# A change to a kernel

A Trainium2 kernel in raw Bass. Each change is traced through the code before it is run; then its result is given, and at the end why.

## The inputs

From the reference program:

~~~python
kernel_name = 'mk_hybrid_d1_jaxref_r8_a42d21'
~~~

The reference program's inputs, by name, type and shape:

~~~text
L0_attn_a_u: float32 [16, 256, 128]
L0_attn_a_W_in: float32 [548, 128]
L0_attn_a_conv_w: float32 [288, 1, 4]
L0_attn_a_conv_b: float32 [288]
L0_attn_a_dt_bias: float32 [4]
L0_attn_a_A_log: float32 [4]
L0_attn_a_D: float32 [4]
L0_attn_a_norm_w: float32 [256]
L0_attn_a_W_out: float32 [128, 256]
L0_attn_b_Win: float32 [512, 128]
L0_attn_b_A_log: float32 [256, 16]
L0_attn_b_WB: float32 [16, 128]
L0_attn_b_WC: float32 [16, 128]
L0_attn_b_Wdt: float32 [256, 128]
L0_attn_b_bdt: float32 [256]
L0_attn_b_dt_bias: float32 [256]
L0_attn_b_gamma: float32 [256]
L0_attn_b_beta: float32 [256]
L0_attn_b_Wout: float32 [128, 256]
L0_ffn_wqkv: float32 [2, 128, 1536]
L0_ffn_q_scale: float32 [2, 64]
L0_ffn_k_scale: float32 [2, 64]
L0_ffn_wo: float32 [2, 512, 128]
L0_ffn_ln_g: float32 [2, 128]
L0_ffn_ln_b: float32 [2, 128]
L0_ffn_w1: float32 [2, 128, 682]
L0_ffn_b1: float32 [2, 682]
L0_ffn_w2: float32 [2, 341, 128]
L0_ffn_b2: float32 [2, 128]
~~~

## The kernel

This version passes the check below. Parts that the changes do not touch are left out, as marked.

~~~python
import numpy as np
import concourse.bass as bass
from concourse import mybir
from contextlib import ExitStack
D, SEQ, BATCH = 128, 256, 16
NT = 2 * SEQ
PAIRS = BATCH // 2
NTOK = BATCH * SEQ
HEADS, DH, WINDOW, DEPTH = 8, 64, 64, 2
INNER = HEADS * DH
HID = 341
HID_TILES = [(0, 128), (128, 128), (256, HID - 256)]
# ... lines 13 to 23 left out
    at, out = 0, {}
# ... lines 25 to 28 left out
FIRST, N_FIRST = layout([
# ... lines 30 to 39 left out
BF, N_BF = layout([("ident16", 128), ("band", 256), ("causal", 384), ("sel", 32 * 128)])
def program(nc, x_in, first_in, rest_in, bf_in, out):
# ... lines 42 to 44 left out
    with ctx:
        def sb(name, shape, dt=f32):
            return ctx.enter_context(nc.sbuf_tensor(name, shape, dt))
        def sem(name):
            return ctx.enter_context(nc.semaphore(name))
        X = sb("X", [128, NTOK])
        first = sb("first", [128, N_FIRST])
        rest = sb("rest", [128, N_REST])
        tabs16 = sb("tabs16", [128, N_BF], bf16)
# ... lines 54 to 56 left out
        def W(name, a=0, b=None, p0=0, p=128):
            at, n = REST[name]
            return rest[p0:p, at + a:at + (n if b is None else b)]
# ... lines 60 to 76 left out
        psum = ctx.enter_context(nc.psum_tensor("psum", [128, 8, 512], f32))
        bank = [psum[:, k, :] for k in range(8)]
        STAT = bank[7]
# ... lines 80 to 83 left out
        CEN2 = sb("CEN2", [128, NT])
        LSQ2 = sb("LSQ2", [128, NT])
# ... lines 86 to 100 left out
        out_bias_b = sb("out_bias_b", [128, 1])
        tab = sb("tab", [128, DEPTH, 2, 4, DH])
# ... lines 103 to 108 stand in the diff
        pre_ps = sem("pre_ps")
        pre_b = sem("pre_b")
        ZS = shared("ssd", [128, 2, NT])
        Y = shared("ssd", [128, 2, NT])
        YS = shared("ssd", [128, 2, NT])
        used["mamba"] = used["ssd"]
        ZA = [ZS, shared("ssd", [128, 2, NT])]
        XA = [shared("ssd", [128, 2, NT]) for _ in range(2)]
        BA = [shared("ssd", [NS, NT]) for _ in range(2)]
        CA = [shared("ssd", [NS, NT]) for _ in range(2)]
        sp = sb("sp", [128, 8, 16])
        adt = sb("adt", [128, 2, 16])
        SEG_BANK, Y_BANK, CB_BANK, X_BANK = (bank[0], bank[1]), (bank[2], bank[3]), bank[4], (bank[6], bank[5])
        win_bc = shared("ssd", [128, 48])
        BCT = shared("ssd", [48, 2, SEQ])
        CBM = shared("ssd", [128, 2, 384])
        XN = shared("ssd", [128, 2, SEQ + CONV - 1])
# ... lines 126 to 144 left out
        a_lm = sem("a_lm")
        a_mm = sem("a_mm")
# ... lines 147 to 157 left out
        R = shared("layers", [128, NTOK])
        QKT = [shared("layers", [128, 8, NT]) for _ in range(2)]
        VT = [shared("layers", [128, 6, INNER]) for _ in range(2)]
        OT = [shared("layers", [128, 4, NT]) for _ in range(2)]
        HA = [sb(f"HA{k}", [128, NT]) for k in range(2)]
# ... lines 163 to 175 left out
        GE = shared("layers", [128, 3, NT])
        S_BANK, P_BANK, O_BANK = (bank[0], bank[1]), bank[2], bank[0][:, 256:512]
# ... lines 178 to 198 left out
        f_h = sem("f_h")
        f_pj = sem("f_pj")
# ... lines 201 to 210 left out
        f_vp = sem("f_vp")
        f_v = sem("f_v")
        f_vm = (sem("f_vm0"), sem("f_vm1"))
        class Norm:
            def __init__(self, tag):
                (self.ready, self.mean, self.cen, self.sq, self.var, self.log, self.rs, self.out) = (
                    sem(f"{tag}_{x}") for x in ("ready", "mean", "cen", "sq", "var", "log", "rs", "out"))
        inner, outer = Norm("fi"), Norm("fo")
# ... lines 219 to 221 left out
        AV = shared("mamba", [128, 2, NT])
        WV = shared("mamba", [128, 2, NT])
        LV = shared("mamba", [128, 2, NT])
        PV = shared("mamba", [128, 2, NT])
        U = [shared("mamba", [128, 2, NT]) for _ in range(2)]
        LD = [shared("mamba", [128, 2, NT]) for _ in range(2)]
        BR = shared("mamba", [96, NT])
        BS = [sb(f"BS{k}", [96, NT], bf16) for k in range(2)]
        RG = shared("mamba", [128, DEEP, NT])
        AB = shared("mamba", [128, DEEP, NT])
        WU = shared("mamba", [128, DEEP, NT])
        HS = shared("mamba", [128, DEEP, NT])
        CS = shared("mamba", [128, 2, NT])
        PC = shared("mamba", [128, DEEP, NT])
# ... lines 236 to 241 stand in the diff
        m_rg = sem("m_rg")
        m_ab = sem("m_ab")
# ... lines 244 to 271 left out
        m_g = sem("m_g")
# ... lines 273 to 284 left out
        class Slot:
            def __init__(self, eng, ph, i, j, last=None):
                self.eng, self.ph, self.i, self.j = eng, ph, i, j
                last = j if last is None else last
                self.looped = not isinstance(i, int)
                self.post = 1 <= j and last <= SLOTS
                self.pre = -1 <= j and last <= SLOTS - 2
                self.ahead = last + 2 < SLOTS
                self.outer = last + 2 < PAIRS
                self.last = last
            def has(self, m):
                return 0 <= self.j + m and self.last + m < SLOTS
            def side(self, m=0):
                return (self.j + m) % 2
            def layer(self, m):
                assert (self.j + m) // PAIRS == (self.last + m) // PAIRS
                return (self.j + m) // PAIRS
            def tokens(self, m):
                at = (self.j + m) % PAIRS * NT
                return bass.ds(self.i * (2 * NT) + at, NT) if self.looped else slice(at, at + NT)
            def wait_ge(self, semaphore, per, n, slot=0):
                self.count(semaphore, 2 * per, per * (SLOTS * self.ph + self.j + slot) + n)
            def wait_pair(self, semaphore, slot):
                self.count(semaphore, 2, PAIRS * self.ph + (self.j + slot) % PAIRS + 1)
            def count(self, semaphore, per_turn, const):
                if not self.looped:
                    if const > 0:
                        self.eng.wait_ge(semaphore, const)
                else:
                    assert const > 0
                    self.eng.wait_ge(semaphore, self.i * per_turn + const)
            def heads(self, g):
                m, g = g // 8, g % 8
                return (m, g) if self.has(m) else None
# ... lines 319 to 331 left out
        class Turn:
# ... lines 333 to 341 left out
            def wait_ge(self, semaphore, per, n, pair=0):
                const = per * (self.j + pair) + n
                if self.looped:
                    assert const > 0
                    self.eng.wait_ge(semaphore, self.i * (2 * per) + const)
                elif const > 0:
                    self.eng.wait_ge(semaphore, const)
            def tokens(self, m):
                at = (self.j + m) * NT
                return bass.ds(self.i * (2 * NT) + at, NT) if self.looped else slice(at, at + NT)
# ... lines 352 to 367 left out
        def item(k, h, behind):
            h -= behind + FIRST_ITEM
            m, h = (1, h) if h >= 0 else (0, h + 8 * SPACING)
            exists = k.pre if m else k.has(0)
            return (m, h // SPACING) if exists and h % SPACING == 0 else None
# ... lines 373 to 380 stand in the diff
                k.wait_ge(f_v, 4, 2 * b + 2, slot=1)
                sp_.dma_start(v[0:64, 4 + b, :], v[64:128, 2 * b, :]).then_inc(f_vm[b], 16)
                sp_.dma_start(v[64:128, 4 + b, :], v[0:64, 2 * b + 1, :]).then_inc(f_vm[b], 16)
            def sp_slot(k):
# ... lines 385 to 387 left out
                if k.ph and k.post and k.layer(-1) == DEPTH - 1:
                    k.wait_pair(f_x, -1)
                    sp_.dma_start(out[:, k.tokens(-1)], X[:, k.tokens(-1)]).then_inc(out_done, 16)
            for ph in range(2):
                passes(sp_, ph, sp_slot)
# ... lines 393 to 399 stand in the diff
                if t.ahead:
                    t.wait_ge(ln_cen, 1, 1, pair=2)
                    nc.gpsimd.tensor_tensor(LSQ[:, :], CEN[:, :], CEN[:, :], ALU.mult).then_inc(ln_sq, 1)
            def decays(t):
                t.wait_ge(a_adt, 1, 1)
                for q in range(8):
                    b, h = divmod(q, SSD_HEADS)
                    t.wait_ge(a_seg, 8, q - 1)
                    a = adt[:, t.j % 2, :].rearrange("p (b t h) -> p b t h", b=2, t=2)[:, b, :, h:h + 1]
                    nc.gpsimd.tensor_tensor(AM[:, q % 2, 0:2, :], F("strict").rearrange("p (t s) -> p t s", t=2),
# ... lines 410 to 417 stand in the diff
            def scaled(k, m, n):
                k.wait_ge(f_rope, 8, n + 1, slot=m)
# ... lines 420 to 429 left out
            def square_centred(wait, norm, centred, square):
                wait(norm.cen)
                nc.gpsimd.tensor_tensor(square, centred, centred, ALU.mult).then_inc(norm.sq, 1)
            def pool_slot(k):
# ... lines 434 to 437 left out
                for g in range(8):
                    if item(k, 4 * g, 2):
                        rotated(k, *item(k, 4 * g, 2))
                    if k.heads(g + 1):
                        proportions(k, *k.heads(g + 1))
                    if item(k, 4 * g, 2):
                        scaled(k, *item(k, 4 * g, 2))
                    if k.outer and g == 0:
                        square_centred(outer_at, outer, CEN2[:, :], LSQ2[:, :])
                    if k.post and g == 2:
# ... lines 448 to 456 stand in the diff
            def odd_times_c(t, s):
                k = 2 * s + 1
# ... lines 459 to 469 left out
            def pool_turn(t):
                for k in range(STEPS):
                    if t.states:
                        if k >= 2:
                            weighted_input(t, k)
# ... lines 475 to 481 stand in the diff
                        t.wait_ge(m_ln, 1, 1, pair=1)
# ... lines 483 to 499 left out
            pool.wait_ge(m_g, 2 * PAIRS)
            layers_pool(1)
# ... lines 502 to 508 stand in the diff
                seg = SEG_BANK[q % 2]
# ... lines 510 to 515 left out
            def c_times_b(t, b):
# ... lines 517 to 519 left out
                mm(CB_BANK[:, 0:256], ba[:, SEQ * b:SEQ * b + 128], ca[:, SEQ * b:SEQ * b + SEQ], start=True, stop=True)
                mm(CB_BANK[:, 256:384], ba[:, SEQ * b + 128:SEQ * b + SEQ], ca[:, SEQ * b + 128:SEQ * b + SEQ],
                   start=True, stop=True).then_inc(a_cb, 1)
            def heads_out(t, p):
                b, h = divmod(2 * p, SSD_HEADS)
# ... lines 525 to 528 left out
                both = [(Y_BANK[h // 2][64 * r:64 * r + 64, SEQ * b:SEQ * b + SEQ],
# ... lines 530 to 534 left out
            def a_pe_norm(t, h):
                if h == 11:
# ... lines 537 to 542 stand in the diff
                    mm(STAT, F("mean128"), LSQ[:, :], start=True, stop=True).then_inc(ln_var, 1)
            def a_pe_beginning(t, h):
                if h == 2:
                    t.wait_ge(ln_out, 1, 1, pair=1)
                    t.wait_ge(a_xt, 4, 4)
                    for tt in range(4):
                        b, tile = divmod(tt, 2)
                        last = mm(X_BANK[1][:, 4 * tt:4 * tt + 4], XN[:, b, 3 + 128 * tile:131 + 128 * tile],
                                  F("a_win", 544, 548), start=True, stop=True)
                    last.then_inc(a_dt, 1)
                    mm(X_BANK[0], F("a_win", 256, 384), XN[:, :, 3:3 + SEQ], start=True, stop=True).then_inc(a_z, 1)
                elif h == 4:
                    t.wait_ge(a_spd, 2, 1, pair=1)
                    mm(X_BANK[1], F("a_win", 384, 512), XN[:, :, 3:3 + SEQ], start=True, stop=True).then_inc(a_z, 1)
                elif h == 8:
                    t.wait_ge(a_cx, 8, 4, pair=1)
                    mm(X_BANK[0][0:48, :], win_bc[:, :], XN[:, :, 3:3 + SEQ], start=True, stop=True).then_inc(a_z, 1)
                    t.wait_ge(a_cx, 8, 8, pair=1)
                    mm(X_BANK[1], F("a_win", 0, 128), XN[:, :, 3:3 + SEQ], start=True, stop=True).then_inc(a_z, 1)
                elif h == 11:
                    t.wait_ge(a_cv, 4, 4, pair=1)
                    mm(X_BANK[0], F("a_win", 128, 256), XN[:, :, 3:3 + SEQ], start=True, stop=True).then_inc(a_z, 1)
                elif h in (14, 15):
                    part = h - 14
                    t.wait_ge(a_act, 6, 5 + part, pair=1)
                    for tt in (2 * part, 2 * part + 1):
                        for k in range(2):
                            at = 256 * (tt % 2) + 128 * k
                            last = nc.tensor.transpose(X_BANK[1 - part][:, at:at + 128],
                                                       XA[(t.j + 1) % 2][:, k, 128 * tt:128 * tt + 128], F("ident"))
                    last.then_inc(a_xtp, 1)
            def a_pe_ending(t, h):
                if h in (4, 5):
# ... lines 576 to 579 left out
                    last = mm(t.stat, F("mean256"), YS[:, half, :], start=half == 0, stop=half == 1)
                    if half:
                        last.then_inc(a_ms, 1)
                elif h in (8, 9):
# ... lines 584 to 586 left out
                    last = mm(t.stat, F("a_wout", 128 * half, 128 * half + 128), Y[:, half, :], start=half == 0, stop=half == 1)
                    if half:
                        last.then_inc(a_out, 1)
            def a_pe_turn(t):
                for h in range(16):
# ... lines 592 to 600 left out
                        a_pe_ending(t, h)
                    if t.after:
# ... lines 603 to 608 stand in the diff
                        heads_out(t, h // 4 - 1)
                if t.states:
                    heads_out(t, 3)
            def wait_scores(k, m, g):
                b, j = divmod(g, 4)
# ... lines 614 to 616 left out
            def scores(k, m, g):
                b, j = divmod(g, 4)
                q, key = QKT[k.side(m)][:, j, :], QKT[k.side(m)][:, 4 + j, :]
                halves = [(S_BANK[r], slice(64 * r, 64 * r + 64)) for r in range(2)]
                first_key = SEQ * b
                for tile in range(2):
                    cols = slice(128 * tile, 128 * tile + 128)
                    for window in range(2):
                        at = first_key + 128 * tile + 64 * window
                        seen = first_key + (64 + 64 * window if tile else 0)
                        for s, rows in halves:
                            last = mm(s[64 * window:64 * window + 64, cols], q[rows, at:at + 64], key[rows, seen:seen + 128],
                                      start=True, stop=True)
                            if tile and window:
                                last.then_inc(f_sim, 1)
            def flip(k, m, g):
                k.wait_ge(f_rp, 8, g + 1, slot=m)
                k.wait_ge(f_pta, 8, g, slot=m)
                for r in range(2):
                    for tile in range(2):
                        at = 256 * r + 128 * tile
                        last = nc.tensor.transpose(P_BANK[:, at:at + 128],
                                                   P[:, 2 * (g % 2) + r, 128 * tile:128 * tile + 128], F("ident"))
                last.then_inc(f_ptp, 1)
            def weigh(k, m, g, following):
# ... lines 642 to 653 left out
                for r, (o, head, pt) in enumerate(halves):
                    if r and following:
                        wait_scores(k, *following)
                    last = mm(o[:, 192:256], v[:, 2 * b + 1, head], pt[:, 192:256], start=True, stop=True)
                last.then_inc(f_pv, 1)
            def out_projection(k, half):
# ... lines 660 to 664 left out
                for j in (2 * half, 2 * half + 1):
                    last = mm(STAT, W(f"wo{l}", 128 * j, 128 * j + 128), OT[k.side(-1)][:, j, :], start=j == 0, stop=j == 3)
# ... lines 667 to 674 left out
            def hidden(k, half, m, done):
                at, size = HID_TILES[m]
# ... lines 677 to 696 left out
            def down_projection(k, m):
                size = HID_TILES[m][1]
                k.wait_ge(f_ga, 3, max(m, 1) + 1, slot=-1)
                last = mm(STAT, W(f"w2{k.layer(-1)}", 128 * m, 128 * m + 128, p=size), GE[0:size, m, :],
# ... lines 701 to 703 left out
            def outer_mean(k, stat=STAT):
                if k.j > -2:
                    k.wait_pair(outer.log, 1)
                k.wait_ge(f_r2, 1, 1, slot=-2)
                mm(stat, F("mean128"), X[:, k.tokens(2)], start=True, stop=True).then_inc(outer.mean, 1)
            def outer_var(k, stat=STAT):
                k.wait_pair(outer.sq, 2)
                mm(stat, F("mean128"), LSQ2[:, :], start=True, stop=True).then_inc(outer.var, 1)
            def project(k, m, n):
                tt, part = divmod(n, 2)
                if n == 0:
                    k.wait_ge(f_h, 1, 1, slot=m)
                k.wait_ge(f_prod, 8, n - 1, slot=m)
                mm(QK_BANK[n % 2], HA[k.side(m)][:, 128 * tt:128 * tt + 128],
                   W(f"wqkv{k.layer(m)}", INNER * part, INNER * part + INNER), start=True, stop=True).then_inc(f_pj, 1)
            def project_v(k, tt):
                k.wait_ge(f_h, 1, 1, slot=1)
# ... lines 721 to 726 left out
                mm(V_BANK, HA[k.side(1)][:, 128 * tt:128 * tt + 128], W(f"wqkv{k.layer(1)}", 2 * INNER, 3 * INNER),
                   start=True, stop=True).then_inc(f_vp, 1)
            def to_features(k, m, n):
                part = n % 2
                k.wait_ge(f_qk, 8, n + 1, slot=m)
                k.wait_ge(f_qkt, 8, n, slot=m)
                for c in range(4):
                    last = nc.tensor.transpose(T_BANK[:, 128 * c:128 * c + 128],
                                               CQ[:, part, 128 * c:128 * c + 128], F("ident"))
                last.then_inc(f_xp, 1)
# ... lines 737 to 760 stand in the diff
                    if h in at:
                        pe_ending(Turn(pe, 0, PAIRS), at[h])
                else:
                    at = {5: 4, 6: 5, 13: 8, 14: 9}
                    if h in at:
                        a_pe_ending(Turn(pe, 0, PAIRS), at[h])
# ... lines 767 to 772 stand in the diff
                    outer_var(k)
                if k.post:
# ... lines 775 to 789 left out
                    elif h == 29:
                        for m in range(3):
# ... lines 792 to 799 stand in the diff
                for g in range(8):
                    if k.heads(g - 1):
# ... lines 802 to 806 left out
                    if k.j == -1 and g == 6:
                        pe.wait_ge(m_x if k.ph else a_x, PAIRS)
# ... lines 809 to 832 left out
            def half_sum(stat, k, weight, source, done):
                last = mm(stat, weight(k), source[:, k, :], start=k == 0, stop=k == 1)
# ... lines 835 to 880 left out
            def accumulate(t, k):
                t.wait_ge(m_pco if k % 2 else m_pce, NS, k // 2 + 1)
                if k < 2:
                    t.wait_ge(m_g, 2, k + 1, pair=-1)
# ... lines 885 to 887 left out
            def pe_turn(t):
                if t.states:
                    spread_c(t, 1)
                for k in range(STEPS):
# ... lines 892 to 900 left out
                    if t.final and k == 1:
                        t.wait_ge(m_zs, 2, 2)
                        outer_mean(Slot(pe, 1, 0, -2), SIDE)
                    if t.final and k == 7:
                        outer_var(Slot(pe, 1, 0, -2), SIDE)
# ... lines 906 to 909 left out
                    spread_c(t, 0, pair=1)
                    spread_b(t, 1, pair=1)
# ... lines 912 to 917 stand in the diff
        @block.scalar
        def _(act):
# ... lines 920 to 926 stand in the diff
                if h == 2:
                    for half in range(2):
                        t.wait_ge(a_yg, 2, half + 1, pair=-1)
                        A(YS[:, half, :], Y[:, half, :], ACT.Square).then_inc(a_ysq, 1)
# ... lines 931 to 941 left out
            def a_act_beginning(t, h):
                side = (t.j + 1) % 2
# ... lines 944 to 951 left out
                elif h == 12:
                    for k in range(2):
                        t.wait_ge(a_cx, 8, 4 * k + 4, pair=1)
                        A(XA[side][:, k, :], XA[side][:, k, :], ACT.Silu, bias=F("a_convb", k, k + 1)).then_inc(a_act, 1)
# ... lines 956 to 960 left out
                    for k in range(2):
                        t.wait_ge(a_z, 5, k + 4, pair=1)
                        A(ZA[side][:, k, :], X_BANK[1 - k], ACT.Silu).then_inc(a_act, 1)
                    nc.scalar.preload_act_table_set(EXP_LN)
            def a_act_turn(t):
                for h in range(16):
# ... lines 967 to 972 left out
                        a_act_ending(t, h)
                    if t.after:
# ... lines 975 to 981 stand in the diff
                k.wait_ge(f_nb, 16, 2 * g + r + 1, slot=m)
                A(p[:, 0:128], p[:, 0:128], ACT.Exp, bias=NB[:, s, r, 0:1], scale=-1.0, accum_out=LS[:, s, r, 0:1])
                A(p[:, 128:256], p[:, 128:256], ACT.Exp, bias=NB[:, s, r, 1:2], scale=-1.0,
                  accum_out=LS[:, s, r, 1:2]).then_inc(f_exp, 1)
            def flipped(k, m, g):
                k.wait_ge(f_pv, 8, g - 1, slot=m)
                k.wait_ge(f_ptp, 8, g + 1, slot=m)
                A(PT[:, g % 2, :], P_BANK, ACT.Copy).then_inc(f_pta, 1)
            def inverse_root(norm, wait, variance, root):
# ... lines 991 to 993 left out
                A(root, root, ACT.Exp, scale=-0.5).then_inc(norm.rs, 1)
            def gelus(k):
                for m, (at, size) in enumerate(HID_TILES):
                    k.wait_ge(f_g, 3, m + 1, slot=-1)
                    A(GE[0:size, m, :], HID_BANK[1][m][0:size, :], ACT.Gelu,
                      bias=b1f[0:size, k.layer(-1), 3 + m:4 + m]).then_inc(f_ge, 1)
                nc.scalar.preload_act_table_set(EXP_LN)
            def squares(k, m, n):
                k.wait_ge(f_pj, 8, n + 1, slot=m)
                k.wait_ge(f_rope, 8, n - 1, slot=m)
                A(SQN[:, n % 2, :], QK_BANK[n % 2], ACT.Square).then_inc(f_sq, 1)
            def values(k, tt):
                k.wait_ge(f_vp, 4, tt + 1, slot=1)
                A(VT[k.side(1)][:, tt, :], V_BANK, ACT.Copy).then_inc(f_v, 1)
# ... lines 1008 to 1012 left out
            def features(k, m, n):
                tt, part = divmod(n, 2)
                k.wait_ge(f_xp, 8, n + 1, slot=m)
                A(QKT[k.side(m)][:, 4 * part:4 * part + 4, 128 * tt:128 * tt + 128],
                  T_BANK.rearrange("p (c t) -> p c t", t=128), ACT.Copy).then_inc(f_qkt, 1)
# ... lines 1018 to 1023 stand in the diff
                    if h in at:
# ... lines 1025 to 1029 left out
            def act_dense(k, h):
# ... lines 1031 to 1035 left out
                    k.wait_pair(semaphore, 2)
                if k.outer and h == 5:
# ... lines 1038 to 1045 stand in the diff
                    norms(k, *item(k, h, 3))
                if k.pre and h in (14, 30):
# ... lines 1048 to 1070 left out
            def act_ending(t, k):
                if k == 7:
                    for half in range(2):
                        t.wait_ge(m_cen, 2, half + 1, pair=-1)
                        A(YS[:, half, :], Y[:, half, :], ACT.Square).then_inc(m_sq, 1)
# ... lines 1076 to 1124 left out
            def copy_c(t, s):
                t.wait_ge(m_bc, NS, s + 1)
                t.wait_ge(m_pco, NS, s - 1)
                A(CS[:, s % 2, :], C_BANK[s % 2], ACT.Copy).then_inc(m_cs, 1)
            def act_turn(t):
                for k in range(STEPS):
# ... lines 1131 to 1148 left out
                        act_beginning(t, k)
                    if t.final and k == 10:
# ... lines 1151 to 1156 stand in the diff
            act.wait_ge(m_g, 2 * PAIRS)
            layers_act(1)
        @block.vector
        def _(dve):
            v = nc.vector
            TT, TS, STT = v.tensor_tensor, v.tensor_scalar, v.scalar_tensor_tensor
            v.memset(eps_col[:, :], EPS)
            v.memset(unscale_col[:, :], LN_UNSCALE)
            v.memset(XN[:, :, 0:CONV - 1], 0.0)
            v.memset(HA[0][:, :], 0.0)
# ... lines 1167 to 1173 stand in the diff
            TS(win_bc[:, 32:48], F("a_win", 528, 544), 1.0, None, ALU.mult)
            for k in range(2):
                last = TS(F("a_wout", 128 * k, 128 * k + 128), F("a_wout", 128 * k, 128 * k + 128),
                          F("a_normw", k, k + 1), None, ALU.mult)
            last.then_inc(pre_a, 1)
            dve.wait_ge(in_x, 16)
            dve.wait_ge(pre_a, 1)
            def a_dve_ending(t, h):
# ... lines 1182 to 1185 left out
                elif h == 1:
                    for k in range(2):
                        t.wait_ge(a_yd, 2, k + 1, pair=-1)
                        TT(Y[:, k, :], Y[:, k, :], ZA[(t.j - 1) % 2][:, k, :], ALU.mult).then_inc(a_yg, 1)
                elif h == 7:
                    t.wait_ge(a_rs, 1, 1, pair=-1)
                    for k in range(2):
                        t.wait_ge(a_yg, 2, k + 1, pair=-1)
                        TT(Y[:, k, :], Y[:, k, :], LRS2[:, :], ALU.mult).then_inc(a_yn, 1)
                elif h == 10:
                    xs = X[:, t.tokens(-1)]
                    t.wait_ge(a_out, 1, 1, pair=-1)
                    TT(xs, xs, t.stat, ALU.add).then_inc(a_x, 1)
            def conv_bc(t, taps):
                src = pair(X_BANK[0][0:48, :])
                for i in taps:
                    t.wait_ge(a_cv, 4, i, pair=1)
                    if i == 0:
                        t.wait_ge(a_act, 6, 4)
                        t.wait_ge(a_z, 5, 3, pair=1)
                        TS(BCT[:, :, :], src, F("a_convc", 3, 4, p=48), None, ALU.mult).then_inc(a_cv, 1)
                    else:
                        STT(BCT[:, :, i:], src[:, :, 0:SEQ - i], F("a_convc", 3 - i, 4 - i, p=48), BCT[:, :, i:],
                            ALU.mult, ALU.add).then_inc(a_cv, 1)
            def conv_x(t, k, taps):
                src, dst = pair(X_BANK[k]), pair(XA[(t.j + 1) % 2][:, k, :])
                for i in taps:
                    if i == 0:
                        t.wait_ge(a_z, 5, k + 1, pair=1)
                        TS(dst, src, F("a_convw", 4 * k + 3, 4 * k + 4), None, ALU.mult).then_inc(a_cx, 1)
                    else:
                        t.wait_ge(a_cx, 8, 4 * k + i, pair=1)
                        STT(dst[:, :, i:], src[:, :, 0:SEQ - i], F("a_convw", 4 * k + 3 - i, 4 * k + 4 - i), dst[:, :, i:],
                            ALU.mult, ALU.add).then_inc(a_cx, 1)
# ... lines 1220 to 1229 stand in the diff
                    t.wait_ge(a_xtp, 2, tt // 2 + 1)
                    at = 256 * (tt % 2)
                    TT(XT[t.j % 2][:, tt, :].rearrange("p (h d) -> p h d", h=SSD_HEADS),
                       X_BANK[1 - tt // 2][:, at:at + 256].rearrange("p (h d) -> p h d", h=SSD_HEADS),
                       sp[:, 7, 4 * tt:4 * tt + 4].unsqueeze(2).to_broadcast([128, SSD_HEADS, DH]), ALU.mult).then_inc(a_xt, 1)
            def a_dve_beginning(t, h):
                side = (t.j + 1) % 2
                if h == 0:
# ... lines 1238 to 1240 left out
                    TT(XN[:, :, CONV - 1:], pair(CEN), pair(LRS), ALU.mult).then_inc(ln_out, 1)
                elif h == 3:
                    t.wait_ge(a_dt, 1, 1, pair=1)
                    TT(sp[:, 0, :], X_BANK[1][:, 0:16], F("a_dtb"), ALU.add).then_inc(a_spd, 1)
# ... lines 1245 to 1324 left out
            def centre(norm, wait, src, mean, dst):
                wait(norm.mean)
                TT(dst, src, mean, ALU.subtract).then_inc(norm.cen, 1)
            def normalise(norm, wait, centred, root, dst):
                wait(norm.rs)
                wait(norm.cen)
                TT(dst, centred, root, ALU.mult).then_inc(norm.out, 1)
            def gated(k, m):
                size = HID_TILES[m][1]
                k.wait_ge(f_a, 3, m + 1, slot=-1)
                STT(GE[0:size, m, :], HID_BANK[0][m][0:size, :], b1f[0:size, k.layer(-1), m:m + 1],
                    GE[0:size, m, :], ALU.add, ALU.mult).then_inc(f_ga, 1)
            def after_feed_forward(k):
                r = R[:, k.tokens(-1)]
                k.wait_ge(f_ff, 1, 1, slot=-1)
                STT(r, STAT, W(f"b2{k.layer(-1)}"), r, ALU.add, ALU.add).then_inc(f_r2, 1)
                if k.layer(-1) == DEPTH - 1:
                    k.wait_ge(f_r2, 1, 1, slot=-1)
                    xs = X[:, k.tokens(-1)]
                    TT(xs, xs, r, ALU.add).then_inc(f_x, 1)
            def shift_ahead(k):
                if k.layer(2):
                    k.wait_ge(f_r2, 1, 1, slot=2 - PAIRS)
                else:
                    k.wait_pair(outer.out, 2)
                k.wait_ge(f_pj, 8, 8)
                k.wait_ge(f_vp, 4, 4)
                shifted(R[:, k.tokens(2)], HA[k.side(2)], f_h)
# ... lines 1353 to 1368 stand in the diff
                for t in range(2):
# ... lines 1370 to 1376 stand in the diff
            def scan_biases():
                TT(dt_bias_b[:, :], W("b_bdt"), W("b_dtb"), ALU.add)
# ... lines 1379 to 1400 stand in the diff
                k.wait_ge(f_xp, 8, n - 1, slot=m)
                x = QK_BANK[part].rearrange("p (h r d) -> p h r d", h=HEADS, r=2)
                t = tab[:, k.layer(m), tt % 2, :, :]
                TT(CQ[:, part, :].rearrange("p (h d) -> p h d", h=HEADS), QK_BANK[part].rearrange("p (h d) -> p h d", h=HEADS),
# ... lines 1405 to 1407 left out
                for r in range(2):
                    sin = t[:, 2 + part, 32 * r:32 * r + 32].unsqueeze(1).to_broadcast([128, HEADS, 32])
                    last = TT(y[:, :, r, :], x[:, :, 1 - r, :], sin, ALU.mult)
                last.then_inc(f_prod, 1)
            def sums(k, m, n):
                k.wait_ge(f_sq, 8, n + 1, slot=m)
                k.wait_ge(f_sl, 8, n - 1, slot=m)
                v.reduce_sum(SM[:, n % 2, :], SQN[:, n % 2, :].rearrange("p (h d) -> p h d", d=DH), AX.X).then_inc(f_sm, 1)
# ... lines 1416 to 1519 left out
            def dve_beginning(t, k):
# ... lines 1521 to 1551 left out
                elif k in (23, 26):
# ... lines 1553 to 1555 left out
                    TT(z, z, SIDE, ALU.mult).then_inc(m_zs, 1)
            def dve_turn(t):
                if t.states:
                    times_b(t, 0)
                for k in range(STEPS):
# ... lines 1561 to 1567 left out
                        dve_ending(t, k)
                    if t.after:
# ... lines 1570 to 1577 stand in the diff
            dve.wait_ge(m_g, 2 * PAIRS)
            layers_dve(1)
def shape_tables():
# ... lines 1581 to 1586 left out
    t = np.arange(SEQ, dtype=np.float32)
    freqs = (t[:, None] * inv_freq[None, :]).astype(np.float32).astype(np.float64)
    base = (half.astype(np.float64) + 0.4 * DH) / (1.4 * DH)
    scale = base[None, :] ** ((t.astype(np.float64) - SEQ // 2) / (WINDOW // 2))[:, None]
# ... lines 1591 to 1614 left out
    for name, (at, n) in sizes.items():
# ... lines 1616 to 1625 left out
    A = {k[10:]: a for k, a in g.items() if k.startswith("L0_attn_a_")}
# ... lines 1627 to 1661 left out
~~~

## The check

Each version is built for the chip and then run in the instruction-level simulator with its race detector on. The run must end, and the outputs must be finite and agree with the reference within bounds. A version can fail by a data race, a semaphore race, a deadlock, NaN or inf, wrong values, a read of memory that it has not written, or a refusal by the build. The simulator fills memory that was never written with NaN and refuses most reads of bytes that still belong to an earlier tile. The race detector takes semaphore waits and drains, with what follows from them, as order. Queue order serves between TensorE's matmuls and transposes, except in the row-tile case below; on another engine it does not order a compute instruction's write after an earlier compute instruction's read, whatever the distance. It also counts as data races, when nothing orders them, two engines on one PSUM bank and 32-partition quadrant, reads included; two matmuls from different row tiles of one tiling mode into one bank and quadrant; and two Pool instructions in which different Q7 cores both read or both write the same 16 partitions, the cores being counted from each operand's start partition. A wait on an engine's compute instruction covers its earlier compute instructions. Most reads of SBUF or PSUM bytes last written under another tensor's name are refused, padding included.

## Change 1, to the kernel above

~~~diff
--- before.py
+++ after.py
@@ -103,6 +103,8 @@
         b1f = sb("b1f", [128, DEPTH, 6])
         in_first = sem("in_first")
         in_x = sem("in_x")
+        in_tabs = sem("in_tabs")
+        in_xs = sem("in_xs")
         in_rest = sem("in_rest")
         pre_a = sem("pre_a")
         pre_aexp = sem("pre_aexp")
@@ -236,6 +238,7 @@
         B_BANK, C_BANK, ACC_BANK = (bank[0], bank[2]), (bank[1], bank[3]), (bank[4], bank[5])
         SIDE = bank[6]
         CLOSE = bank[1]
+        NARROW = bank[0][:, 384:512]
         STEPS = 2 * NS
         m_bb = sem("m_bb")
         m_bc = sem("m_bc")
@@ -373,8 +376,9 @@
         @block.sync
         def _(sp_):
             sp_.dma_start(first[:, :], first_in).then_inc(in_first, 16)
-            sp_.dma_start(X[:, :], x_in).then_inc(in_x, 16)
-            sp_.dma_start(tabs16[:, :], bf_in).then_inc(in_first, 16)
+            sp_.dma_start(X[:, 0:2 * NT], x_in[:, 0:2 * NT]).then_inc(in_x, 16)
+            sp_.dma_start(tabs16[:, :], bf_in).then_inc(in_tabs, 16)
+            sp_.dma_start(X[:, 2 * NT:], x_in[:, 2 * NT:]).then_inc(in_xs, 16)
             sp_.dma_start(rest[:, :], rest_in).then_inc(in_rest, 16)
             def mixed_values(k, b):
                 v = VT[k.side(1)]
@@ -393,7 +397,7 @@
             sp_.wait_ge(out_done, 16 * PAIRS)
         @block.gpsimd
         def _(pool):
-            pool.wait_ge(in_first, 32)
+            pool.wait_ge(in_first, 16)
             def pool_heads(t):
                 if t.states:
                     decays(t)
@@ -410,8 +414,6 @@
                                             a.to_broadcast([128, 2, 128]), ALU.mult)
                     nc.gpsimd.tensor_tensor(AM[:, q % 2, 2, :], F("ones"), a[:, 1, :].to_broadcast([128, 128]),
                                             ALU.mult).then_inc(a_am, 1)
-                    if t.final and q == 3:
-                        square_first(0)
             def rotated(k, m, n):
                 k.wait_ge(f_prod, 8, n + 1, slot=m)
                 nc.gpsimd.tensor_tensor(CQ[:, n % 2, :], CQ[:, n % 2, :], SQN[:, n % 2, :], ALU.add).then_inc(f_rope, 1)
@@ -448,9 +450,14 @@
                         square_centred(inner_at, inner, CEN[:, :], LSQ[:, :])
             def layers_pool(ph):
                 passes(pool, ph, pool_slot)
-            def square_first(ph):
-                first = Slot(pool, ph, 0, -2)
+            def square_first():
+                first = Slot(pool, 1, 0, -2)
                 square_centred(lambda semaphore: first.wait_pair(semaphore, 2), outer, CEN2[:, :], LSQ2[:, :])
+            def normalise_first(t):
+                first = Slot(pool, 1, 0, -2)
+                t.wait_ge(m_g, 2, 2, pair=-1)
+                first.wait_pair(outer.rs, 2)
+                nc.gpsimd.tensor_tensor(R[:, first.tokens(2)], CEN2[:, :], LSQ2[:, :], ALU.mult).then_inc(outer.out, 1)
             staged(pool, pool_heads)
             pool.wait_ge(a_yd, 2 * PAIRS)
             layers_pool(0)
@@ -475,7 +482,9 @@
                         if k % 2 == 0 and k >= 4:
                             odd_times_c(t, k // 2 - 2)
                     if t.final and k == 5:
-                        square_first(1)
+                        square_first()
+                    if t.final and k == 13:
+                        normalise_first(t)
                     if not t.after:
                         continue
                     if k == 16:
@@ -502,7 +511,7 @@
         @block.tensor
         def _(pe):
             mm = nc.tensor.matmul
-            pe.wait_ge(in_first, 32)
+            pe.wait_ge(in_first, 16)
             pe.wait_ge(pre_a, 1)
             pe.wait_ge(in_x, 16)
             def segsum(t, q):
@@ -537,6 +546,8 @@
                     t.wait_ge(ln_log, 1, 1, pair=1)
                     if t.before:
                         t.wait_ge(a_x, 1, 1, pair=-1)
+                    if t.j == 0:
+                        pe.wait_ge(in_xs, 16)
                     mm(STAT, F("mean128"), X[:, t.tokens(2)], start=True, stop=True).then_inc(ln_mean, 1)
                 elif h == 14:
                     t.wait_ge(ln_sq, 1, 1, pair=2)
@@ -603,6 +614,8 @@
                         a_pe_beginning(t, h)
                     if t.ahead:
                         a_pe_norm(t, h)
+                    if t.j == PAIRS - 3:
+                        narrow_sums(h)
                     if t.final:
                         a_pe_final(t, h)
                     if t.states and h in (5, 9, 13):
@@ -737,24 +750,25 @@
             def small_sums(l):
                 for g in range(2):
                     for m, (at, size) in enumerate(HID_TILES):
-                        mm(X_BANK[1][0:size, 8 * l + 3 * g + m:8 * l + 3 * g + m + 1],
+                        mm(NARROW[0:size, 8 * l + 3 * g + m:8 * l + 3 * g + m + 1],
                            W(f"w1{l}", HID * g + at, HID * g + at + size), W(f"lb{l}"), start=True, stop=True)
+            def narrow_sums(h):
+                if h in (3, 7):
+                    pe.wait_ge(in_rest, 16)
+                    small_sums((h - 3) // 4)
+                elif h == 11:
+                    for k in range(2):
+                        last = mm(NARROW[:, 16:17], W("b_wout", 128 * k, 128 * k + 128), W("b_beta", k, k + 1),
+                                  start=k == 0, stop=k == 1)
+                    last.then_inc(pre_ps, 1)
             def a_pe_final(t, h):
                 first = Slot(pe, 0, 0, -2)
                 if h == 2:
                     t.wait_ge(a_xt, 4, 4)
                     pe.wait_ge(a_x, 1)
                     outer_mean(first, X_BANK[0])
-                elif h in (6, 10):
-                    pe.wait_ge(in_rest, 16)
-                    small_sums((h - 6) // 4)
-                elif h == 8:
+                elif h == 6:
                     outer_var(first, X_BANK[0])
-                elif h == 11:
-                    for k in range(2):
-                        last = mm(X_BANK[1][:, 16:17], W("b_wout", 128 * k, 128 * k + 128), W("b_beta", k, k + 1),
-                                  start=k == 0, stop=k == 1)
-                    last.then_inc(pre_ps, 1)
             def pe_closing(k, h):
                 if k.ph:
                     at = {3: 1, 4: 2, 8: 5, 9: 6, 15: 13, 16: 14}
@@ -767,6 +781,8 @@
             def pe_dense(k, h):
                 if k.j == -1:
                     pe_closing(k, h)
+                if item(k, h, -1):
+                    project(k, *item(k, h, -1))
                 if k.outer and h == 1:
                     outer_mean(k)
                 if k.outer and h == 4:
@@ -792,8 +808,6 @@
                             down_projection(k, m)
                 if item(k, h, 6):
                     to_features(k, *item(k, h, 6))
-                if item(k, h, 0):
-                    project(k, *item(k, h, 0))
                 if k.pre and h in (3, 7, 13, 29):
                     project_v(k, (3, 7, 13, 29).index(h))
             def pe_slot(k):
@@ -912,6 +926,7 @@
                 if t.states:
                     for k in range(STEPS - 3, STEPS):
                         accumulate(t, k)
+            pe.wait_ge(in_tabs, 16)
             pairs(pe, pe_turn)
             pe.wait_ge(m_g, 2 * PAIRS)
             layers_pe(1)
@@ -920,7 +935,7 @@
             A = nc.scalar.activation
             EXP_LN = "natural_log_exp_and_others"
             nc.scalar.preload_act_table_set(EXP_LN)
-            act.wait_ge(in_first, 32)
+            act.wait_ge(in_first, 16)
             A(a_exp[:, :], F("a_alog"), ACT.Exp).then_inc(pre_aexp, 1)
             act.wait_ge(pre_a, 1)
             def a_act_ending(t, h):
@@ -975,7 +990,11 @@
                         a_act_beginning(t, h)
                     if t.ahead:
                         a_act_norm(t, h)
-                    if t.final and h == 10:
+                    if t.final and h == 5:
+                        first = Slot(act, 0, 0, -2)
+                        first.wait_pair(outer.cen, 2)
+                        A(LSQ2[:, :], CEN2[:, :], ACT.Square).then_inc(outer.sq, 1)
+                    if t.final and h == 7:
                         root_first(0, X_BANK[0])
             def exponentials(k, m, g, r):
                 p, s = P[:, 2 * (g % 2) + r, :], g % 2
@@ -1018,6 +1037,15 @@
             def root_first(ph, variance):
                 first = Slot(act, ph, 0, -2)
                 inverse_root(outer, lambda semaphore: first.wait_pair(semaphore, 2), variance, LSQ2[:, :])
+            def shift_first():
+                first = Slot(act, 1, 0, -2)
+                first.wait_pair(outer.out, 2)
+                first.wait_ge(f_pj, 8, 8)
+                first.wait_ge(f_vp, 4, 4)
+                src, dst = R[:, first.tokens(2)], HA[first.side(2)]
+                A(dst[0:64, :], src[0:64, :], ACT.Copy)
+                A(dst[64:128, :].rearrange("p (b t) -> p b t", b=2)[:, :, 1:],
+                  src[64:128, :].rearrange("p (b t) -> p b t", b=2)[:, :, 0:SEQ - 1], ACT.Copy).then_inc(f_h, 1)
             def act_closing(k, h):
                 if k.ph:
                     at = {5: 7, 9: 10}
@@ -1038,8 +1066,8 @@
                     inverse_root(outer, outer_at, STAT, LSQ2[:, :])
                 if k.post and h == 14:
                     inverse_root(inner, inner_at, STAT, LSQ[:, :])
-                if item(k, h, 1):
-                    squares(k, *item(k, h, 1))
+                if item(k, h, 0):
+                    squares(k, *item(k, h, 0))
                 if item(k, h, 7):
                     features(k, *item(k, h, 7))
                 if item(k, h, 3):
@@ -1151,6 +1179,8 @@
                         root_first(1, SIDE)
                     if k == 10:
                         nc.scalar.preload_act_table_set(SIG_TANH)
+                    if t.final and k == 18:
+                        shift_first()
                 if t.states:
                     copy_c(t, NS - 1)
             pairs(act, act_turn)
@@ -1167,7 +1197,7 @@
             v.memset(HA[1][:, :], 0.0)
             v.memset(HF[:, :], 0.0)
             v.memset(P[:, :, :], 0.0)
-            dve.wait_ge(in_first, 32)
+            dve.wait_ge(in_first, 16)
             dve.wait_ge(pre_aexp, 1)
             TS(win_bc[:, 0:16], F("a_win", 512, 528), 1.0, None, ALU.mult)
             v.memset(win_bc[:, 16:32], 0.0)
@@ -1220,10 +1250,14 @@
             def masked(t, b):
                 t.wait_ge(a_cb, 2, b + 1)
                 t.wait_ge(a_mm, 8, 4 * b + 4, pair=-1)
+                if t.j == 0 and b == 0:
+                    dve.wait_ge(in_tabs, 16)
                 TT(CBM[:, b, :], CB_BANK[:, 0:384], T16("causal"), ALU.mult).then_inc(a_cm, 1)
             def a_dve_norm(t, h):
                 if h == 12:
                     t.wait_ge(ln_mean, 1, 1, pair=2)
+                    if t.j == 0:
+                        dve.wait_ge(in_xs, 16)
                     TT(CEN[:, :], X[:, t.tokens(2)], STAT, ALU.subtract).then_inc(ln_cen, 1)
             def x_times_dt(t):
                 for tt in range(4):
@@ -1353,16 +1387,15 @@
             def centre_first(ph, mean):
                 first = Slot(dve, ph, 0, -2)
                 centre(outer, lambda semaphore: first.wait_pair(semaphore, 2), X[:, first.tokens(2)], mean, CEN2[:, :])
-            def normalise_first(ph):
-                first = Slot(dve, ph, 0, -2)
+            def normalise_first():
+                first = Slot(dve, 0, 0, -2)
                 normalise(outer, lambda semaphore: first.wait_pair(semaphore, 2), CEN2[:, :], LSQ2[:, :],
                           R[:, first.tokens(2)])
-                shift_ahead(first)
             def layer_weights(l):
                 for g in range(2):
                     for m, (at, size) in enumerate(HID_TILES):
                         c = 3 * g + m
-                        TT(b1f[0:size, l, c:c + 1], X_BANK[1][0:size, 8 * l + c:8 * l + c + 1],
+                        TT(b1f[0:size, l, c:c + 1], NARROW[0:size, 8 * l + c:8 * l + c + 1],
                            W(f"b1{l}", c, c + 1, p=size), ALU.add)
                 TS(W(f"w1{l}"), W(f"w1{l}"), W(f"lg{l}"), None, ALU.mult)
             def layer_tables(l):
@@ -1370,7 +1403,7 @@
                     TT(tab[:, l, t, :, :].rearrange("p a d -> p (a d)"), W("rotary", 4 * DH * t, 4 * DH * t + 4 * DH),
                        W(f"qks{l}"), ALU.mult)
             def scan_weights():
-                v.tensor_copy(out_bias_b[:, :], X_BANK[1][:, 16:17])
+                v.tensor_copy(out_bias_b[:, :], NARROW[:, 16:17])
                 for k in range(2):
                     TS(W("b_wout", 128 * k, 128 * k + 128), W("b_wout", 128 * k, 128 * k + 128), W("b_gamma", k, k + 1),
                        None, ALU.mult)
@@ -1379,22 +1412,24 @@
                 TS(sg_bias[:, :], W("b_alog"), -1.0, float(np.log(2.0)), ALU.mult, ALU.add)
                 TS(th_bias[:, :], W("b_alog"), -0.5, float(0.5 * np.log(2.0)), ALU.mult, ALU.add).then_inc(pre_b, 1)
             def a_dve_final(t, h):
-                if h == 3:
+                if h == 0:
                     dve.wait_ge(in_rest, 16)
                     layer_tables(0)
+                elif h == 1:
+                    layer_tables(1)
+                elif h == 3:
+                    centre_first(0, X_BANK[0])
                 elif h == 4:
-                    centre_first(0, X_BANK[0])
-                elif h == 5:
-                    layer_tables(1)
-                elif h == 12:
-                    normalise_first(0)
-                elif h == 13:
                     dve.wait_ge(pre_ps, 1)
                     layer_weights(0)
-                elif h == 15:
+                elif h == 6:
                     layer_weights(1)
+                elif h == 8:
                     scan_weights()
                     scan_biases()
+                elif h == 9:
+                    normalise_first()
+                    shift_ahead(Slot(dve, 0, 0, -2))
             def products(k, m, n):
                 tt, part = divmod(n, 2)
                 k.wait_ge(f_sq, 8, n + 1, slot=m)
@@ -1570,8 +1605,6 @@
                         dve_beginning(t, k)
                     if t.final and k == 3:
                         centre_first(1, SIDE)
-                    if t.final and k == 13:
-                        normalise_first(1)
             pairs(dve, dve_turn)
             for k in (0, 1):
                 dve_ending(Turn(dve, 0, PAIRS), k)
~~~

### Trace

1. Inventory, in diff order.
- New semaphores in_tabs and in_xs. NARROW = bank[0][:, 384:512].
- SP: X split at 2*NT (in_x, in_xs). tabs16 moves from in_first to in_tabs, and the in_first waits drop from 32 to 16.
- Pool: square_first leaves phase 0. normalise_first(t) is added in phase 1 at k == 13 and writes R.
- PE: in_xs wait at j == 0. Small sums move from bank 5 in the final turn to NARROW in turn PAIRS-3 = 5, at h = 3, 7, 11. outer_var moves to h == 6. project moves from offset 0 to -1 at the head of pe_dense. in_tabs wait before pairs.
- ACT: LSQ2 square at h == 5, root at h == 7, squares at offset 0, shift_first at k == 18 writes HA and increments f_h.
- DVE: in_tabs and in_xs waits. Reads of NARROW move to h = 4, 6, 8 of the final turn. normalise moves to h == 9. The phase 1 normalise is removed.

2. Loads. Each of in_first, in_x, in_tabs, in_xs now has one DMA adding 16, and each wait asks 16, so full counts are met. The Trainium skill's DMA page says only the full 16 means the data has landed. Turns -2 and -1 take tokens(2) = pairs 0 and 1, columns 0:1024, under in_x. Turn 0 takes pair 2, columns 1024:1536, behind `pe.wait_ge(in_xs, 16)` and the same wait on DVE. Later turns follow on those engines. This closes.

3. tabs16. The printed phase 0 use is `T16("causal")` in masked, guarded at j == 0, b == 0 on DVE. Later DVE uses follow in its program. PE waits before the second phase. Other uses are in left-out lines. No fault is shown.

4. Phase 0 first norm, final turn j = 7. PE h == 2 gives mean; DVE h == 3 waits it and writes CEN2 (cen); ACT h == 5 waits cen and writes LSQ2 (sq); PE h == 6 waits sq and writes bank 6 (var); ACT h == 7 waits var and writes LSQ2 (rs); DVE h == 9 waits rs and cen. Each step comes later than its source, so no cycle shows. Square on ACT is legal SBUF to SBUF, and LSQ2 is rewritten only after var has been computed from it.

5. Phase 1 first norm. Pool squares at k == 5. normalise_first waits `t.wait_ge(m_g, 2, 2, pair=-1)`: 2*(7-1)+2 = 14, pair 6's second gate. It then waits outer.rs and writes R[:, 0:512]. Is the operand legal? CEN2, LSQ2 and R are SBUF, so yes. ACT shift_first waits outer.out, then f_pj for slot -2: 8*(16-2)+8 = 120, and f_vp 60. These cover the last readers of HA[0]. The first column of rows 64:128 stays zero from the memset. f_h now has increments from ACT as well as DVE. DVE's next one follows its whole turn 7 and `dve.wait_ge(m_g, 2 * PAIRS)`; its detailed waits on ACT are in left-out lines, so nothing is claimed against it.

6. project at offset -1. project n still waits `k.wait_ge(f_prod, 8, n - 1, slot=m)`, so item n-2 has left QK_BANK[n%2]. squares at offset 0 waits f_pj n+1. The dependency waits move with the calls. For item, h becomes h + 1 - FIRST_ITEM; FIRST_ITEM is left out. No cycle shows.

7. NARROW's bytes. The seg tiles live in `SEG_BANK = (bank[0], bank[1])`. AM has three 128-column blocks, so seg plausibly fills columns 0:384 and NARROW uses 384:512: no overwrite. The highest column is 8*1+3+2 = 13, and the bias column is 16, within 128. Bit clearing: each start=True narrow matmul clears bank 0's bits, and the k = 0, 1 bias pair is adjacent on PE. Values survive into turn 7, since clearing leaves data alone. The numeric question closes.

8. Are the engines kept apart on bank 0? The PSUM page of the Trainium skill counts a collision by bank × quadrant, disjoint columns and read against read included. In turn 7 `t.states` is true (the removed `t.final and q == 3` sat inside decays, which runs only under t.states). So segsum q = 0, 2, 4, 6 go to bank 0 across the sixteen h steps, and the decay stage reads them from there. Meanwhile DVE executes `TT(b1f..., NARROW[0:size, ...], ...)` at h == 4 and 6 and `tensor_copy(out_bias_b, NARROW[:, 16:17])` at h == 8. Its only added guard is `dve.wait_ge(pre_ps, 1)`, met since turn 5.

9. Does something order PE's seg writes around those reads? Nothing increments after layer_weights(0) or (1); the next increment in scan_biases is pre_b, whose consumers serve the phase 0 layers. Try the middle of the turn: seg q = 2 or 4 is released to PE by Pool's a_am and by the reader of the earlier seg. Pool runs ahead on `t.wait_ge(a_seg, 8, q - 1)`, with two AM buffers, and that does not look at DVE's NARROW reads. PE's h == 4 beginning wait is absent because t.after is false in the final turn. The heads_out wait at h == 5 covers only heads multiplied before DVE's h == 4 reads, so it does not order the seg q = 4 write at h == 6 after them. Exact segsum waits (lines 510 to 515) are left out, yet a wait there for an earlier seg's consumer does not name the NARROW reads issued between consumers.

10. The writing side in turn 5: at h == 3, 7 PE waits only in_rest before writing bank 0, and at h == 11 nothing of its own. The reader of an even seg may still be in bank 0. segsum's reuse wait protects a bank before its next seg, whereas the narrow matmuls come between such waits. Previously the destination was bank 5 in the final turn, after that bank's pair work, so the removed placement carried the separation. Partitions 0:128 share all quadrants.

11. Weighing. Loads, norm chain, SBUF moves and semaphore counts close as printed. The outstanding risk is bank 0: PE narrow writes beside the seg reader in turn 5, then DVE NARROW reads beside seg writes and reads in turn 7, disjoint in columns but equal in bank and quadrant. The hidden segsum waits leave some doubt. The forecast is a PSUM bank conflict reported as a data race.

Verdict before the run: it fails with a data race (chance of passing: 32 in 100).

### Result

The version failed with a data race.

~~~text
PsumBankConflict: PSUM bank conflict (core 0): Activation READ(psum) and the earlier PE WRITE(psum) both use PSUM bank 0, partitions 0-31, and nothing orders them: the earlier instruction is PE instruction #419 and engine Activation is only synchronized with PE instructions through #408.
Prior Instruction I-3606 :  PE Matmult out=[dt.float32@psum_set+389:[[4096, 85], [1, 1]]] in=[dt.float32@rest_set+3634:[[8366, 128], [1, 1]], dt.float32@rest_set+3157:[[8366, 128], [1, 85]]] start_tensor_calc=True stop_tensor_calc=True tile_size=(128, 128) tile_position=(0, 0) 
Current Instruction I-13228 : ACT Activation wait:S[a_mm]>=41 out=[dt.float32@arena_set+10806:[[27136, 128], [1, 384]]] in=[dt.float32@psum_set:[[4096, 128], [1, 384]], 0, 1, 0] func=ActivationFunctionType.Exp  update:S[a_lm]++1
~~~

## Trying a fix

Step 10 found it. PE #419, at column 389 = 384 + 5, is the last `small_sums(0)` matmul of turn 5; the Activation Exp over columns 0:384, waiting `a_mm` >= 41, reads the same bank and knows PE only through #408. Steps 8 and 9 name the DVE half.

~~~diff
--- before.py
+++ after.py
@@ -239,5 +239,5 @@
         SIDE = bank[6]
         CLOSE = bank[1]
-        NARROW = bank[0][:, 384:512]
+        NARROW = X_BANK[1][:, 384:512]
         STEPS = 2 * NS
         m_bb = sem("m_bb")
@@ -615,6 +615,4 @@
                     if t.ahead:
                         a_pe_norm(t, h)
-                    if t.j == PAIRS - 3:
-                        narrow_sums(h)
                     if t.final:
                         a_pe_final(t, h)
@@ -753,13 +751,12 @@
                         mm(NARROW[0:size, 8 * l + 3 * g + m:8 * l + 3 * g + m + 1],
                            W(f"w1{l}", HID * g + at, HID * g + at + size), W(f"lb{l}"), start=True, stop=True)
-            def narrow_sums(h):
-                if h in (3, 7):
-                    pe.wait_ge(in_rest, 16)
-                    small_sums((h - 3) // 4)
-                elif h == 11:
-                    for k in range(2):
-                        last = mm(NARROW[:, 16:17], W("b_wout", 128 * k, 128 * k + 128), W("b_beta", k, k + 1),
-                                  start=k == 0, stop=k == 1)
-                    last.then_inc(pre_ps, 1)
+            def narrow_sums():
+                pe.wait_ge(in_rest, 16)
+                for l in range(DEPTH):
+                    small_sums(l)
+                for k in range(2):
+                    last = mm(NARROW[:, 16:17], W("b_wout", 128 * k, 128 * k + 128), W("b_beta", k, k + 1),
+                              start=k == 0, stop=k == 1)
+                last.then_inc(pre_ps, 1)
             def a_pe_final(t, h):
                 first = Slot(pe, 0, 0, -2)
@@ -768,4 +765,5 @@
                     pe.wait_ge(a_x, 1)
                     outer_mean(first, X_BANK[0])
+                    narrow_sums()
                 elif h == 6:
                     outer_var(first, X_BANK[0])
~~~

In the final turn no beginning uses bank 5, and PE's `a_xt` wait at h == 2 covers its last readers. DVE reads at h == 4 to 8 follow `pre_ps`; `f_h` at h == 9 orders them before projections. DVE already waits for that PE step at h == 3, so no new cycle shows. Left-out uses of bank 5 and a hidden fault in the phase 1 handover to Pool and Activation remain the risks. Chance of passing: 66 in 100.

The patched version passed the check.

The run confirms that nothing reported remains once the small sums sit in bank 5 behind `a_xt`; it was not made on a chip. It tests the moves of bank and turn only together. The patch cures the fault and gives up the turn 5 placement: all the sums are now issued at h == 2 of the final turn. DVE still reads them at h == 4, 6 and 8.

## Why change 1 failed

The deciding rule, in the check and the Trainium skill's PSUM page, is bank × 32-partition quadrant, not address. Before the change the sums went to bank 5 in the final turn, after `t.wait_ge(a_xt, 4, 4)` had covered DVE's `x_times_dt` reads there. A chip would be harmed if the two overlap: the page measures `PSUM_COLLISION` and mostly wrong data for the colliding reader. This kernel on a chip: not run.

The trace in hindsight. Step 10 decided it: "The reader of an even seg may still be in bank 0", with PE waiting only on `in_rest`. Step 7's guess about columns 0:384 agrees with the read in the message.

False:
- Step 8, "Its only added guard is `dve.wait_ge(pre_ps, 1)`": the change moved that wait from h == 13 to h == 4 and added no guard for these reads.
- Step 9, "Nothing increments after layer_weights(0) or (1); the next increment in scan_biases is pre_b": the printed h == 7 ending increments `a_yn` twice, before scan_biases at h == 8.

The second suspected fault, DVE reading `NARROW` in turn 7 beside seg traffic, was reported by no run, and step 9 leaves it resting on the left-out segsum waits. The patched version takes those reads out of bank 0 as well. Its pass also supports the verdicts of steps 2 to 6, whose hunks it keeps.

To carry over. When small matmul outputs move into spare columns of a PSUM bank that another engine still reads or writes, check for a wait between its accesses and the new writes, whichever comes first, in every bank and quadrant that they share. Disjoint columns do not separate them.
